# A change to a kernel

A Trainium2 kernel in Tile. Each change is traced through the code before it is run; then its result is given, and at the end why.

## The inputs

From the reference program:

~~~python
kernel_name = 'mk_cond_resid_d2_seqx_r8_4ef627'
~~~

The reference program's inputs, by name, type and shape:

~~~text
x: float32 [64, 32, 512]
itok_B_0_15: int32 [64]
itok_Bx16_0_63: int32 [64, 16]
itok_B_207_1644: int32 [64]
L0_cond_weights: float32 [16, 32, 32]
L1_cond_Wq: float32 [4096, 512]
L1_cond_Wk: float32 [1024, 512]
L1_cond_Wv: float32 [1024, 512]
L1_cond_Wo: float32 [512, 4096]
L1_cond_q_norm_w: float32 [128]
L1_cond_k_norm_w: float32 [128]
L1_cond_k_cache: float32 [64, 32, 8, 128]
L1_cond_v_cache: float32 [64, 32, 8, 128]
~~~

## The kernel

This version passes the check below. Parts that the changes do not touch are left out, as marked.

~~~python
import math
from collections import defaultdict
from contextlib import ExitStack
import numpy as np
import concourse.bass as bass
import concourse.tile as tile
from concourse import mybir
from concourse.masks import make_identity
from concourse._compat import with_exitstack
F32 = mybir.dt.float32
I32 = mybir.dt.int32
AF = mybir.ActivationFunctionType
ALU = mybir.AluOpType
AX = mybir.AxisListType
PSUM = bass.MemoryType.PSUM
DRAM = bass.MemoryType.DRAM
P = 128
B, S, HID = 64, 32, 512
D, HQ, HK = 128, 32, 8
REP = HQ // HK
PAGES, PSIZE, NPP = 64, 32, 16
L = NPP * PSIZE
LK = L + S
NCOND = 16
BT = P // S
NT = B // BT
NHH = 2
GH = HK // NHH
QH = GH * REP
KC = HID // P
VC = L // P
THETA = 10000.0
EPS = 1e-6
SCALE = 1.0 / math.sqrt(D)
NEG = -1e30
PSLOT = P // PSIZE
TWO_PI = 2.0 * math.pi
# ... lines 38 to 40 left out
ROUND = 12582912.0
PI_IN = 3.1415925
RAW = 3
SLABS = 2
KH = 3
KEEP = 2
WARM = 10
TRIG = 2
DEN_LOW, DEN_HIGH = 1e-15, 1e15
# ... lines 50 to 70 left out
):
    nc = tc.nc
    HD = D // 2
    const = ctx.enter_context(tc.tile_pool(name="const", bufs=1))
    dram = ctx.enter_context(tc.tile_pool(name="dram", bufs=1, space=DRAM))
# ... lines 76 to 79 left out
    cond_row = const.tile([1, NT, BT], I32, tag="cond", name="cond_row")
    lens_sb = const.tile([P, NT], I32, tag="lens", name="lens_sb")
    freq = const.tile([P, HD], F32, tag="freq", name="freq")
    norm_w = {}
    for name in ("q", "k"):
        norm_w[name] = const.tile([P, D], F32, tag=f"norm_{name}", name=f"norm_{name}")
    pages_sb = const.tile([B, NPP], I32, tag="pages", name="pages_sb")
    part_i = const.tile([P, 1], I32, tag="part_i", name="part_i")
    nc.gpsimd.iota(part_i, pattern=[[0, 1]], base=0, channel_multiplier=1)
    ident = const.tile([P, P], F32, tag="ident", name="ident")
    make_identity(nc, ident)
    row_i = const.tile([P, 1], I32, tag="row_i", name="row_i")
    nc.vector.tensor_scalar(row_i, part_i, S - 1, None, ALU.bitwise_and)
    row = const.tile([P, 1], F32, tag="row", name="row")
    nc.vector.tensor_copy(row, row_i)
    bds = [const.tile([P, P], F32, tag=f"bd{i}", name=f"bd{i}") for i in range(2)]
    for bd in bds:
        nc.vector.memset(bd, 0.0)
    part = const.tile([P, 1], F32, tag="part", name="part")
    nc.vector.tensor_copy(part, part_i)
    valid = const.tile([P, B, VC], F32, tag="valid", name="valid")
    v_row = const.tile([P, B * VC], I32, tag="v_row", name="v_row")
    pos = const.tile([P, NT], F32, tag="pos", name="pos")
    lens_all = const.tile([P, B], F32, tag="lens_all", name="lens_all")
    half_pi = const.tile([P, 1], F32, tag="half_pi", name="half_pi")
    minus_half = const.tile([P, GH], F32, tag="minus_half", name="minus_half")
    rden = const.tile([P, NT * BT, GH], F32, tag="rden", name="rden")
    counts = const.tile([P, NHH], F32, tag="counts", name="counts")
    def positions():
        nc.vector.memset(half_pi, math.pi / 2)
        nc.vector.memset(minus_half, -0.5)
        nc.vector.tensor_copy(pos, lens_sb)
        nc.vector.tensor_scalar(pos, pos, row, None, ALU.add)
    def reduced(t0, tmp):
        t1 = t0 + TRIG
# ... lines 115 to 122 left out
        nc.vector.tensor_scalar(turns, ang, 1.0 / TWO_PI, ROUND, ALU.mult, ALU.add)
        nc.vector.tensor_scalar(turns, turns, ROUND, None, ALU.subtract)
        nc.vector.scalar_tensor_tensor(red, turns, -C1, ang, ALU.mult, ALU.add)
        nc.vector.scalar_tensor_tensor(red, turns, -C2, red, ALU.mult, ALU.add)
        nc.vector.scalar_tensor_tensor(red, turns, -C3, red, ALU.mult, ALU.add)
        nc.vector.tensor_scalar(red, red, PI_IN, -PI_IN, ALU.min, ALU.max)
    def sines(trig, tmp):
        _, turns, red = (tmp[:, i, :] for i in range(3))
        nc.scalar.activation(trig[:, 1, :, :].rearrange("p t f -> p (t f)"), red, AF.Sin)
        nc.scalar.activation(turns, red, AF.Abs)
        nc.scalar.activation(
            trig[:, 0, :, :].rearrange("p t f -> p (t f)"),
            turns,
            AF.Sin,
            bias=half_pi,
            scale=-1.0,
        )
    def cached_rows(pages_at, lens_at):
        row2 = const.tile([P, 1], F32, tag="row2", name="row2")
        nc.vector.tensor_scalar(row2, row, float(NHH), None, ALU.mult)
        nc.vector.tensor_scalar(
            v_row, pages_at, float(PSIZE * NHH), row2, ALU.mult, ALU.add
        )
        nc.vector.tensor_copy(lens_all, lens_at)
        for c in range(VC):
            key = const.tile([P, 1], F32, tag=f"key{c}", name=f"key{c}")
            nc.vector.tensor_scalar_add(key, part, float(c * P))
            nc.vector.tensor_scalar(valid[:, :, c], lens_all, key, None, ALU.is_gt)
    def other_half(by):
        nc.gpsimd.tensor_scalar(v_row, v_row, by, None, ALU.add)
    x1t_d = [
        dram.tile([P, KC * P], F32, tag=f"x1t_d{t}", name=f"x1t_d{t}") for t in range(NT)
    ]
    acc_d = [dram.tile([P, HID], F32, tag=f"acc_d{t}", name=f"acc_d{t}") for t in range(NT)]
    rot_d = {
        (t, kind): dram.tile([P, 2 * D], F32, tag=f"rot_d{kind}{t}", name=f"rot_d{kind}{t}")
        for t in range(NT)
        for kind in "qk"
    }
    sums_d = [
        [
            dram.tile([P, 3, 2 * 512], F32, tag=f"sums_d{hh}{k}", name=f"sums_d{hh}{k}")
            for k in range(3)
        ]
        for hh in range(NHH)
    ]
    heads_d = [
        dram.tile([4, P, GH + 1, P], F32, tag=f"heads_d{n}", name=f"heads_d{n}")
        for n in range(NHH * NT)
    ]
    def run(exact):
        with ExitStack() as pools:
            steps_of(exact, pools)
    def steps_of(exact, pools):
        def pool(name, bufs, **kw):
            return pools.enter_context(
                tc.tile_pool(name=f"{name}_{int(exact)}", bufs=bufs, **kw)
            )
# ... lines 181 to 195 left out
        v_bufs = [
            wpool.tile([P, VC, GH, D + 1], F32, tag=f"v{i}", name=f"v{i}_{uid}")
            for i in range(2)
        ]
        vn_bufs = [
            wpool.tile([P, GH, D + 1], F32, tag=f"vn{i}", name=f"vn{i}_{uid}")
            for i in range(2)
        ]
        if exact:
            rows = wpool.tile([P, 4, GH + 1, P], F32, tag="rows", name=f"rows_{uid}")
        q_cols = wpool.tile([P, BT - 1, GH + 1, P], F32, tag="q_cols", name=f"q_cols_{uid}")
        q_last = [
            wpool.tile([P, GH + 1, P], F32, tag=f"q_last{i}", name=f"q_last{i}_{uid}")
# ... lines 209 to 212 left out
        def load_w(kind, hh, g=0, part=slice(0, 4), eng=nc.sync):
# ... lines 214 to 219 left out
            if part.start == 0:
                wt[kind, hh, g] = wpool.tile(
# ... lines 222 to 230 left out
        def load_parts(which, hh, at):
            if 0 <= at < 2 * len(which):
                kind, g = which[at // 2]
                load_w(kind, hh, g, slice(at % 2 * 2, at % 2 * 2 + 2))
        outputs = [("o", g) for g in range(GH)]
        def conditions(t, kind):
            _, number = nc.values_load_multi_w_load_instructions(
                cond_row[:, t, :],
                engines=[kind],
                min_val=0,
                max_val=NCOND - 1,
                skip_runtime_bounds_check_because="a batch's condition is one of those there are",
            )
            return number
        def load_cond_weights(t, eng=nc.sync, kind=mybir.EngineType.SP):
            number = conditions(t, kind)
            for i in range(BT):
                blk = slice(i * S, (i + 1) * S)
                eng.dma_start(
                    bds[t % 2][blk, blk],
                    w_cond.rearrange("(n s) e -> n s e", s=S)[bass.ds(number[i], 1)].rearrange(
                        "o s e -> (o s) e"
                    ),
                )
        last_k = []
        def load_k(hh, b, first_pages):
            k_raw = kv.tile([P, NPP, GH, PSIZE], F32, tag="k_t", name=f"k_t_{hh}_{b}_{uid}")
# ... lines 258 to 285 left out
        def fetch(n, c, **place):
            place = place or {"tag": "raw", "bufs": RAW}
            if c == 0 and n == NT * BT:
                other_half(1.0)
            b = n % (NT * BT)
            raw = work.tile([P, GH, D], F32, name=f"raw_{b}_{c}_{uid}", **place)
            nc.gpsimd.indirect_dma_start(
                out=raw.rearrange("p g d -> p (g d)"),
                out_offset=None,
                in_=vc,
                in_offset=bass.IndirectOffsetOnAxis(
# ... lines 297 to 300 left out
        def mask_v(b, c, raw):
            ok = valid[:, b, c : c + 1]
            nc.scalar.activation(v_bufs[b % 2][:, c, :, 0:D], raw, AF.Copy, scale=ok)
        def mask_ones(b):
            nc.gpsimd.tensor_copy(
                v_bufs[b % 2][:, :, :, D], valid[:, b, :].unsqueeze(2).to_broadcast([P, VC, GH])
            )
        class Step:
            def __init__(self, n):
                self.n, self.hh, self.t = n, n // NT, n % NT
                self.name = f"{n}_{uid}"
                self.pair, self.rows, self.rot = None, {}, {}
        def x1_a(st):
            tag, bufs = "acc", 2 if exact else 1
            if 0 < st.n < 6 and not exact:
                tag, bufs = "sums", 2
            elif st.n and not exact:
                tag = ("u2", "u3")[st.n % 2]
            st.acc = work.tile([P, HID], F32, tag=tag, name=f"acc_{st.name}", bufs=bufs)
            src = acc_d[st.t] if st.hh else x[st.t * P : (st.t + 1) * P, :]
            nc.sync.dma_start(st.acc, src)
        def x1_t(st):
            if st.hh:
                st.x1t = work.tile([P, KC, P], F32, tag="x1t", name=f"x1t_{st.name}", bufs=1)
                nc.sync.dma_start(st.x1t.rearrange("p c q -> p (c q)"), x1t_d[st.t])
        def x1_c(st):
            if st.hh:
                return
            pm = ps_p.tile([P, 512], F32, tag="pp", name=f"pmix_{st.name}")
            nc.tensor.matmul(pm, bds[st.t % 2], st.acc, start=True, stop=True)
            nc.vector.tensor_tensor(st.acc, pm, st.acc, ALU.add)
        def x1_b(st):
            if st.hh:
                return
            pm = ps_p.tile([P, KC, P], F32, tag="pp", name=f"px1t_{st.name}")
            for c in range(KC):
                nc.tensor.transpose(pm[:, c, :], st.acc[:, c * P : (c + 1) * P], ident)
            if st.pair is None:
                st.x1t = work.tile(
                    [P, KC, P], F32, tag="x1t" if exact else "u3", name=f"x1t_{st.name}", bufs=1
                )
            nc.scalar.copy(st.x1t, pm)
            if st.n or exact:
                keep_x1t(st, nc.scalar)
        def keep_x1t(st, eng):
            eng.dma_start(x1t_d[st.t], st.x1t.rearrange("p c q -> p (c q)"))
        def keep_x1(st, eng=nc.sync):
            eng.dma_start(acc_d[st.t], st.acc)
        trigs = {}
        def new_trig(t0):
            trig = spare.get(("trig", t0))
            if trig is None:
                trig = work.tile(
                    [P, 2, TRIG, HD], F32, tag="trig", name=f"trig{t0}_{uid}", bufs=1
                )
            trigs[t0 // TRIG] = trig
            return trigs[t0 // TRIG]
        def rot_tile(st, kind):
            table = work.tile([P, 2, 2, HD], F32, tag="rot", name=f"rot_{kind}_{st.name}", bufs=4)
            st.rot[kind] = table
            return table
        def rot_tables(st, kinds=("q", "k")):
            trig = trigs[st.t // TRIG]
            c, s = trig[:, 0, st.t % TRIG, :], trig[:, 1, st.t % TRIG, :]
            for kind in kinds:
                w, table = norm_w[kind], rot_tile(st, kind)
                w1, w2 = w[:, 0:HD], w[:, HD:D]
                nc.gpsimd.tensor_tensor(table[:, 0, 0, :], w1, c, ALU.mult)
                nc.gpsimd.tensor_tensor(table[:, 0, 1, :], w2, c, ALU.mult)
                nc.vector.scalar_tensor_tensor(
                    table[:, 1, 0, :], w2, -1.0, s, ALU.mult, ALU.mult
                )
                nc.gpsimd.tensor_tensor(table[:, 1, 1, :], w1, s, ALU.mult)
        def keep_rot(st, kind, eng=nc.sync):
            eng.dma_start(rot_d[st.t, kind], st.rot[kind].rearrange("p a e f -> p (a e f)"))
        def load_rot(st, kind):
            nc.sync.dma_start(rot_tile(st, kind).rearrange("p a e f -> p (a e f)"), rot_d[st.t, kind])
        def project(st, w, name):
            pp = ps_p.tile([P, 512], F32, tag="pp", name=name)
            for c in range(KC):
                nc.tensor.matmul(
                    pp, st.x1t[:, c, :], w[:, c, :], start=(c == 0), stop=(c == KC - 1)
                )
            return pp
        def squares(pp, name):
            sq = work.tile([P, 4, D], F32, tag="w2", name=f"sq_{name}", bufs=1)
            nc.scalar.activation(
                sq.rearrange("p h d -> p (h d)"), pp, AF.Square, scale=1.0 / math.sqrt(D)
            )
            return sq
        def norm_rope(st, pp, name, kind, sq, to=None):
            cw, sw = st.rot[kind][:, 0], st.rot[kind][:, 1]
            p4 = pp.rearrange("p (h e f) -> p h e f", h=4, e=2)
            r = work.tile([P, 4, 2, HD], F32, tag="w1", name=f"rope_{name}", bufs=1)
# ... lines 395 to 400 left out
            ms = small.tile([P, 4], F32, tag="ms", name=f"ms_{name}")
            nc.vector.tensor_reduce(ms, sq, AX.X, ALU.add)
            nc.vector.tensor_scalar_add(ms, ms, EPS)
            rs = small.tile([P, 4], F32, tag="rs", name=f"rs_{name}")
            nc.gpsimd.tensor_tensor(rs, ms, minus_half, ALU.pow)
            u = work.tile([P, 4, 2, HD], F32, tag="w2", name=f"ropeu_{name}", bufs=1)
# ... lines 407 to 415 left out
            nc.vector.tensor_tensor(
                rd if to is None else to, rd, rs.unsqueeze(2).to_broadcast([P, 4, D]), ALU.mult
            )
            return rd
        def transposed(rd, name):
            pt = ps_p.tile([P, 4, P], F32, tag="pp", name=f"pt_{name}")
            for h in range(4):
                nc.tensor.transpose(pt[:, h, :], rd[:, h, :], ident)
            return pt
        def columns(st, bt):
            return q_last[st.n % 2] if bt == BT - 1 else q_cols[:, bt]
        kept, in_slots = [], []
        def turn_rows(st, i, rd):
            part = work.tile([P, 4, P], F32, tag="slab", name=f"rows{i}_{st.name}", bufs=SLABS)
            nc.vector.transpose(
                part.rearrange("p k (h s) -> p h k s", h=4),
                rd.rearrange("p h (k d) -> p h k d", k=4),
            )
            nc.gpsimd.dma_start(heads_d[st.n][:, :, i, :].rearrange("k p c -> p k c"), part)
        def spread(st, b0, b1):
            src = heads_d[st.n].rearrange("k (b d) i c -> k d b (i c)", b=BT)
            to = q_last[st.n % 2].unsqueeze(1) if b0 == BT - 1 else q_cols
            to = to.rearrange("p b i c -> p b (i c)")
            for k in range(4):
                nc.sync.dma_start(to[k * S : (k + 1) * S], src[k][:, b0:b1, :])
        def by_tensor(st):
            return st.n < 2 or exact
        EARLY = {0: "z", 1: "u2", 2: "sums"}
        outputs_due, squared = [], []
        def finish(st, i, pp, name, kind):
            outputs_due.append((st, i, pp, name, kind))
            if not in_slots:
                square_next()
                norm_next()
        def square_next():
            if outputs_due and not squared:
                _, _, pp, name, _ = outputs_due[0]
                squared.append(squares(pp, name))
        def norm_next():
            if squared:
                st, i, pp, name, kind = outputs_due.pop(0)
                normed(st, i, pp, name, kind, squared.pop())
        def normed(st, i, pp, name, kind, sq):
            if by_tensor(st):
                if exact:
                    to = rows[:, :, i, :]
                else:
                    tag = EARLY.get(i, "slab")
                    to = work.tile(
# ... lines 465 to 474 left out
        def to_columns(st, i, copy=nc.scalar.copy):
            pt = transposed(st.rows[i], f"{i}_{st.name}")
            p4 = pt.rearrange("p h (b s) -> p b h s", b=BT)
            n = BT - 1
            copy(q_cols[:, :, i, :].rearrange("p b (h s) -> p b h s", h=4), p4[:, 0:n])
            copy(columns(st, n)[:, i, :].rearrange("p (h s) -> p h s", h=4), p4[:, n])
        def k_a(st):
            name = f"k_{st.name}"
            finish(st, GH, project(st, wt["k", st.hh, 0], f"pp_{name}"), name, "k")
        def k_b(st):
            to_columns(st, GH)
        def v_a(st):
            v_copy(st, v_product(st))
        def v_product(st):
            return project(st, wt["v", st.hh, 0], f"pp_v_{st.name}")
        def new_v(st):
            st.vn = vn_bufs[st.n % 2]
            return st.vn[:, :, 0:D]
        def v_copy(st, pp):
            nc.scalar.copy(new_v(st), pp.rearrange("p (g d) -> p g d", g=GH))
        def q_a(st, g):
            name = f"q_{st.name}_{g}"
            finish(st, g, project(st, wt["q", st.hh, g], f"pp_{name}"), name, "q")
        def q_b(st, g):
            to_columns(st, g)
        SETS = [(("q", 0), ("q", 1)), (("q", 2), ("q", 3)), (("k", 0), ("v", 0))]
        A11, A12, A21, A22, S1, S2, S4 = range(7)
        S3 = A21
        class Pair:
            def __init__(self, m):
                self.both = steps[2 * m], steps[2 * m + 1]
                self.hh, self.name = self.both[0].hh, f"{m}_{uid}"
                for st in self.both:
                    st.pair = self
        def pair_x(pair):
            pair.x = work.tile([P, 7, 2, P], F32, tag="x", name=f"x_{pair.name}", bufs=1)
            for i, st in enumerate(pair.both):
                st.x1t = pair.x[:, 2 * i : 2 * i + 2].rearrange("p a c q -> p (a c) q")
        def load_x(pair):
            for i, st in enumerate(pair.both):
                nc.sync.dma_start(st.x1t.rearrange("p c q -> p (c q)"), x1t_d[st.t])
        def sums_x(pair, which=(0, 1)):
            a = lambda i: pair.x[:, i].rearrange("p c q -> p (c q)")
            if 0 in which:
                nc.vector.tensor_tensor(a(S1), a(A21), a(A22), ALU.add)
                nc.vector.tensor_tensor(a(S2), a(S1), a(A11), ALU.subtract)
            if 1 in which:
                nc.vector.tensor_tensor(a(S4), a(A12), a(S2), ALU.subtract)
                nc.vector.tensor_tensor(a(S3), a(A11), a(A21), ALU.subtract)
        def halves(hh, k):
            w0, w1 = (wt[kind, hh, g] for kind, g in SETS[k])
            flat = lambda w, i: w[:, 2 * i : 2 * i + 2, :].rearrange("p c e -> p (c e)")
            return flat(w0, 0), flat(w0, 1), flat(w1, 0), flat(w1, 1)
        def sums_tile(name):
            return work.tile([P, 2 * 512], F32, tag="sums", name=name, bufs=2)
        made = {}
        def sums_w(hh, k):
            b11, _, b12, b22 = halves(hh, k)
            nc.vector.tensor_tensor(b12, b12, b11, ALU.subtract)
            t2, t3 = (sums_tile(f"t{i}_{hh}{k}") for i in (2, 3))
            nc.vector.tensor_tensor(t2, b22, b12, ALU.subtract)
            nc.vector.tensor_tensor(t3, t2, b11, ALU.subtract)
            made[hh, k] = t2, t3
        def sums_w4(hh, k):
            for i, t in enumerate(made[hh, k]):
                nc.sync.dma_start(sums_d[hh][k][:, i, :], t)
            t2 = made[hh, k][0]
            nc.vector.tensor_tensor(t2, halves(hh, k)[1], t2, ALU.subtract)
            kept.append(lambda: nc.sync.dma_start(sums_d[hh][k][:, 2, :], t2))
            return t2
        def load_sums(pair, k, i):
            t = sums_tile(f"t{i + 2}_{pair.name}_{k}")
            nc.sync.dma_start(t, sums_d[pair.hh][k][:, i, :])
            pair.t[k, i] = t
        def products(pair, k, first, late_v):
            s0, s1 = pair.both
            e0, e1 = SETS[k]
            name = f"{k}_{pair.name}"
            flat = lambda t: t.rearrange("p h d -> p (h d)")
            def product(bank, i, w, start=False):
                for c in range(2):
                    nc.tensor.matmul(
                        bank,
                        pair.x[:, i, c, :],
                        w[:, c * 512 : (c + 1) * 512],
                        start=start and c == 0,
                        stop=c == 1,
                        skip_group_check=not start,
                    )
            def bank(what):
                return ps_p.tile([P, 512], F32, tag="pp", name=f"{what}_{name}")
            def temp(what):
                return work.tile([P, 512], F32, tag=what, name=f"{what}_{name}", bufs=1)
            def add(to, a, b):
                nc.vector.tensor_tensor(to, a, b, ALU.add)
            def done(st, e, src):
                kind, g = e
                finish(st, g if kind == "q" else GH, src, f"{kind}{g}_{st.name}", kind)
            t = {}
            def p1_p6():
                t[2] = made[pair.hh, k][0] if first else pair.t[k, 0]
                b11, t["b21"], t[1], t["b22"] = halves(pair.hh, k)
                t["a"], t["b"] = bank("pa"), bank("pb")
                product(t["a"], A11, b11, True)
                t["z"] = temp("z")
                nc.scalar.copy(t["z"], t["a"])
                product(t["b"], S2, t[2], True)
                t["u2"] = temp("u2")
                add(t["u2"], t["b"], t["z"])
                if first:
                    t[4] = sums_w4(pair.hh, k)
            def p5_p2():
                t["c"] = bank("pc")
                product(t["c"], S1, t[1], True)
                t["u3"] = temp("u3")
                add(t["u3"], t["c"], t["z"])
                product(t["a"], A12, t["b21"])
                done(s0, e0, t["a"])
            p4 = lambda a: a.rearrange("p (g d) -> p g d", g=GH)
            def p3_p7():
                product(t["c"], S4, t["b22"])
                if e1[0] == "v":
                    add(new_v(s0), p4(t["u2"]), p4(t["c"]))
                else:
                    add(t["u2"], t["c"], t["u2"])
                    done(s0, e1, t["u2"])
                product(t["b"], S3, made[pair.hh, k][1] if first else pair.t[k, 1])
                if e1[0] == "v" and late_v is None:
                    add(new_v(s1), p4(t["u3"]), p4(t["b"]))
                else:
                    add(t["u3"], t["b"], t["u3"])
                    if e1[0] == "v":
                        late_v.append(lambda: nc.scalar.copy(new_v(s1), p4(t["u3"])))
                    else:
                        done(s1, e1, t["u3"])
            def p4_last():
                if not first:
                    t[4] = pair.t[k, 2]
                product(t["b"], A22, t[4])
                add(t["z"], t["b"], t["z"])
                done(s1, e0, t["z"])
            return p1_p6, p5_p2, p3_p7, p4_last
        def out_proj(st, part, halfway=None):
            if part.start == 0:
                st.po = ps_p.tile([P, HID], F32, tag="pp", name=f"pout_{st.name}")
# ... lines 620 to 629 left out
            if part.stop == QH:
                nc.vector.tensor_tensor(st.acc, st.po, st.acc, ALU.add)
                if exact or st is steps[-1]:
                    store(st)
        def store(st):
            nc.sync.dma_start(
                out[st.t * P : (st.t + 1) * P, :] if st.hh else acc_d[st.t], st.acc
            )
        def reload(st):
            st.acc = work.tile([P, HID], F32, tag="acc", name=f"res_{st.name}", bufs=1)
            nc.sync.dma_start(st.acc, acc_d[st.t])
        def new_ot(st):
            st.ot = act.tile([P, QH, P], F32, tag="ot", name=f"ot_{st.name}", bufs=1)
        class Batch:
            def __init__(self, st, bt, first_pages=NPP):
                self.st, self.bt = st, bt
                self.n = st.n * BT + bt
                self.name = f"{st.name}_{bt}"
                self.b = st.t * BT + bt
                self.k_raw, self.pages_left = load_k(st.hh, self.b, first_pages)
                self.k, self.pr = {}, {}
                self.v_t = v_bufs[self.b % 2]
            def fill(self, c):
                mask_v(self.b, c, raws.pop((self.n, c)))
                if c == 0:
                    mask_ones(self.b)
        def queries(ba, g):
            return columns(ba.st, ba.bt)[:, g, :]
        def head_keys(ba, g, eng=None):
            k = spare.get(("kh", ba.n, g))
            if k is None:
                k = work.tile([P, L], F32, tag="kh", name=f"kh_{ba.name}_{g}", bufs=KH)
            k = k.rearrange("p (j r) -> p j r", r=PSIZE)
            if eng is nc.scalar:
                nc.scalar.copy(k, ba.k_raw[:, :, g, :])
            else:
                last["dve"] = nc.vector.tensor_copy(k, ba.k_raw[:, :, g, :]).ins
            ba.k[g] = k.rearrange("p j r -> p (j r)")
        def scores(ba, g):
            ps = ps_s.tile([P, VC, P], F32, tag="ps", name=f"ps_{ba.name}_{g}")
# ... lines 670 to 678 left out
            if pr is None:
                pr = work.tile([P, VC * P], F32, tag="pr", name=f"pr_{ba.name}_{g}", bufs=2)
# ... lines 681 to 683 left out
        def new_scores(st):
            ps = ps_p.tile([P, GH, P], F32, tag="pp", name=f"psn_{st.name}")
            for g in range(GH):
                for bt in range(BT):
                    own = slice(bt * S, (bt + 1) * S)
                    nc.tensor.matmul(
                        ps[own, g, :],
                        columns(st, bt)[:, GH, g * S : (g + 1) * S],
                        columns(st, bt)[:, g, :],
                        start=True,
                        stop=True,
                    )
            st.pn = work.tile([P, GH, P], F32, tag="pn", name=f"pn_{st.name}", bufs=1)
            nc.scalar.activation(st.pn, ps, AF.Exp, scale=SCALE)
        def new_values(st, g0):
            if g0 == 0:
                st.nv = work.tile(
                    [P, BT, GH, D + 1], F32, tag="nv", name=f"nv_{st.name}", bufs=1
                )
            pv = [
                ps_p.tile([P, 2, D + 1], F32, tag="pp", name=f"pnv_{st.name}_{g0}_{bt}")
# ... lines 705 to 718 left out
        def values(ba, g):
            if g % 2 == 0:
                ba.po = ps_o.tile([P, 2, D + 1], F32, tag="po", name=f"po_{ba.name}_{g}")
# ... lines 722 to 729 left out
            if g == 1:
                ba.o = work.tile(
# ... lines 732 to 737 left out
            if g % 2:
                both = slice(g - 1, g + 1)
                t = ba.st.nv[:, ba.bt, both, :]
                nc.vector.tensor_tensor(t, ba.po, t, ALU.add)
                rd = rden[:, ba.b, both]
                nc.vector.reciprocal(rd, t[:, :, D])
                nc.vector.tensor_tensor(
                    ba.o[:, both, :],
                    t[:, :, 0:D],
                    rd.unsqueeze(2).to_broadcast([P, 2, D]),
                    ALU.mult,
                )
        def turn(ba, heads=slice(0, GH)):
            nc.vector.transpose(
                ba.st.ot[:, heads.start * REP : heads.stop * REP, ba.bt * S : (ba.bt + 1) * S],
                ba.o[:, heads, :].rearrange("p g (j d) -> p (g j) d", d=S),
            )
        def exact_batch(ba, key_no):
            st, bt = ba.st, ba.bt
            vn_b = kv.tile([S, GH, D + 1], F32, tag="vn_b", name=f"vn_b_{ba.name}")
            nc.scalar.dma_start(vn_b, st.vn[bt * S : (bt + 1) * S, :, :])
            mask = kv.tile([P, LK], F32, tag="mask", name=f"mask_{ba.name}")
# ... lines 760 to 762 left out
            for g in range(GH):
                name = f"{ba.name}_{g}"
                q = queries(ba, g)
                ps = ps_s.tile([P, LK], F32, tag="ps", name=f"ps_{name}")
# ... lines 767 to 776 left out
                p = work.tile([P, LK], F32, tag="sm", name=f"sm_{name}")
                nm = small.tile([P, 1], F32, tag="nm", name=f"nm_{name}")
# ... lines 779 to 781 left out
                den = small.tile([P, 1], F32, tag="den", name=f"den_{name}")
                nc.scalar.activation(p, p, AF.Exp, bias=nm, scale=-1.0, accum_out=den)
                rd = small.tile([P, 1], F32, tag="rd", name=f"rd_{name}")
                nc.vector.reciprocal(rd, den)
                nc.vector.tensor_scalar(p, p, rd, None, ALU.mult)
                pt = ps_t.tile([P, VC, P], F32, tag="pt", name=f"ppt_{name}")
                for c in range(VC):
                    nc.tensor.transpose(pt[:, c, :], p[:, c * P : (c + 1) * P], ident)
                po = ps_o.tile([P, 2, P], F32, tag="po", name=f"po_{name}")
                nc.tensor.transpose(po[0:S, 1, :], p[:, L:LK], ident)
                pts = work.tile([P, VC + 1, P], F32, tag="pts", name=f"pts_{name}")
# ... lines 793 to 806 left out
        spare = {}
        steps = [Step(n) for n in range(NHH * NT)]
        if not exact:
            nc.scalar.dma_start(cond_row, cond.rearrange("(i s) t -> s t i", s=S)[0:1])
# ... lines 811 to 813 left out
        if exact:
            nc.gpsimd.memset(vn_bufs[0], 0.0)
            nc.gpsimd.memset(vn_bufs[1], 0.0)
            key_no = wpool.tile([P, LK], F32, tag="key_no", name="key_no")
            key_no_i = work.tile([P, LK], I32, tag="sm", name="key_no_i")
# ... lines 819 to 821 left out
            for st in steps:
# ... lines 823 to 828 left out
                if not st.hh:
                    load_cond_weights(st.t)
                x1_a(st)
                x1_t(st)
                x1_c(st)
                x1_b(st)
                if st.t % TRIG == 0:
                    tmp = work.tile([P, 3, TRIG * HD], F32, tag="w1", name=f"ang_{st.name}", bufs=1)
# ... lines 837 to 849 left out
            return
        first, second = steps[0:2]
        x1_a(first)
        w_all = work.tile([S, NCOND, S], F32, tag="pr", name="w_all", bufs=2)
        nc.sync.dma_start(w_all, w_cond.rearrange("(n s) e -> s n e", s=S))
# ... lines 855 to 859 left out
        early = work.tile([P, 7 * 2 * P], F32, tag="x", name="early", bufs=1)
# ... lines 861 to 868 left out
        load_w("v", 0)
        x1_a(second)
        def keep_warm(n):
            warm = ps_p.tile([P, P], F32, tag="pp", name="warm")
            for _ in range(n):
                nc.tensor.matmul(warm, ident, ident, start=True, stop=True)
# ... lines 875 to 886 left out
        trig = work.tile([P, 3, TRIG * HD], F32, tag="w1", name="trig0", bufs=1)
# ... lines 888 to 896 left out
        trig = work.tile([P, 3, TRIG * HD], F32, tag="w1", name="trig1", bufs=1)
# ... lines 898 to 900 left out
        table = small.tile([P, 1], F32, tag="rs", name="table")
# ... lines 902 to 921 left out
        after = Batch(first, 2)
# ... lines 923 to 956 left out
        in_slots.append(True)
        pairs = [Pair(m) for m in range(2, NHH * NT // 2)]
        for pair in pairs:
            pair.t = {}
        plan, ahead = defaultdict(list), defaultdict(list)
        def at(n, slot, *work_of):
            plan[n, slot].extend(work_of)
        def classic(st, n, v_at):
            at(n, 2, lambda: rot_tables(st))
            at(n, 3, lambda: k_a(st))
            for kind in "qk":
                at(n, 3, lambda kind=kind: keep_rot(st, kind, nc.gpsimd))
            for g in range(GH):
                at(n, 4 + g, lambda g=g: q_a(st, g))
            at(n, v_at, lambda: v_a(st))
        def input_of(st, n, load, weights, mix, turned_at):
            at(weights[0], weights[1], lambda: load_cond_weights(st.t))
            at(load[0], load[1], lambda: x1_a(st))
            at(n, mix, lambda: x1_c(st))
            at(n, turned_at, lambda: x1_b(st), lambda: kept.append(lambda: keep_x1(st)))
        def set_of(pair, k, n, slots, first, late_v):
            for slot, work_of in zip(slots, products(pair, k, first, late_v)):
                at(n, slot, work_of)
        def spread_of(st, last_cols):
            ahead[st.n - 1, BT - 1].append(lambda: spread(st, 0, BT - 1))
            last = lambda: spread(st, BT - 1, BT)
            if last_cols is None:
                ahead[st.n - 1, BT - 1].append(last)
            else:
                at(st.n - 1, last_cols, last)
        def angles_of(m, n, slot):
            def angles():
                tmp = work.tile([P, 3, TRIG * HD], F32, tag="w1", name=f"ang{m}", bufs=1)
                reduced(m * TRIG, tmp)
                sines(new_trig(m * TRIG), tmp)
            at(n, slot, angles)
        def tables_of(pair, kind, n, slot):
            for i, st in enumerate(pair.both):
                if st.hh:
                    at(n, slot, lambda st=st: load_rot(st, kind))
                else:
                    at(n, slot + i, lambda st=st: rot_tables(st, kind))
                    at(n, slot + i, lambda st=st: keep_rot(st, kind, nc.gpsimd))
# ... lines 1000 to 1002 left out
        for g in range(GH):
            at(0, 4 + g, lambda g=g: q_a(second, g))
        at(0, 12, lambda: to_columns(second, GH), lambda: to_columns(second, 0, by_vector))
        at(0, 13, lambda: v_a(second), lambda: to_columns(second, 1, by_vector))
        at(
            0,
            14,
            lambda: to_columns(second, 2, by_vector),
            lambda: to_columns(second, 3, by_vector),
        )
        input_of(steps[2], 0, (-1, 0), (-1, 0), 14, 15)
        classic(steps[2], 1, 13)
        input_of(steps[3], 1, (1, 11), (1, 6), 14, 15)
        classic(steps[3], 2, 8)
        spread_of(steps[2], 14)
        at(2, 13, lambda: spread(steps[3], 0, BT - 1))
        at(2, 14, lambda: spread(steps[3], BT - 1, BT))
        for pair in pairs:
            s0, s1 = pair.both
            n = s0.n - 2
            early, fresh = n == 2, n == 2 or s0.n == NT
            if early:
                at(2, 3, lambda pair=pair: pair_x(pair))
                input_of(s0, 2, (1, 15), (1, 15), 4, 5)
                input_of(s1, 2, (2, 4), (2, 2), 6, 7)
                at(2, 8, lambda pair=pair: sums_x(pair))
                angles_of(2, 1, 9)
                tables_of(pair, "q", 2, 8)
                tables_of(pair, "k", 3, 7)
            else:
                at(n - 1, 12, lambda pair=pair: pair_x(pair))
                at(n, 2, lambda pair=pair: sums_x(pair, (0,)))
                at(n, 3, lambda pair=pair: sums_x(pair, (1,)))
                if pair.hh:
                    at(n - 1, 12, lambda pair=pair: load_x(pair))
                    tables_of(pair, "q", n - 1, 14)
                    tables_of(pair, "k", n, 2)
                else:
                    if n == 4:
                        input_of(s0, n - 1, (n - 1, 12), (n - 1, 6), 14, 15)
                        input_of(s1, n - 1, (n - 1, 12), (n - 1, 7), 14, 15)
                    else:
                        input_of(s0, n - 1, (n - 1, 10), (n - 1, 6), 12, 13)
                        input_of(s1, n - 1, (n - 1, 11), (n - 1, 7), 14, 15)
                    angles_of(s0.n // 2, n - 1, 9)
                    tables_of(pair, "q", n, 1)
                    tables_of(pair, "k", n, 4)
            late_v = None if early else []
            if early:
                where = [(0, 2, (10, 11, 12, 13)), (1, 3, (4, 5, 6, 7)), (2, 3, (9, 10, 11, 12))]
            else:
                where = [
                    (0, n, (4, 6, 8, 9)),
                    (2, n, (11, 12, 13, 14)),
                    (1, n + 1, (4, 6, 8, 11)),
                ]
                at(n + 1, 4, lambda late_v=late_v: late_v.pop()())
            for k, m, slots in where:
                set_of(pair, k, m, slots, fresh, late_v)
                if fresh:
                    before = 1 if early or k == 2 else 2
                    at(m, slots[0] - before, lambda pair=pair, k=k: sums_w(pair.hh, k))
                    continue
                early_two = {
                    0: [((n - 1, 10), plan), ((n - 1, BT - 1), ahead)],
                    2: [((n, 9), plan), ((n, 10), plan)],
                    1: [((n + 1, 0), ahead), ((n + 1, 0), ahead)],
                }[k]
                for i, (place, which) in enumerate(early_two):
                    which[place].append(lambda pair=pair, k=k, i=i: load_sums(pair, k, i))
                third = lambda pair=pair, k=k: load_sums(pair, k, 2)
                if k == 2:
                    ahead[n, BT - 1].append(third)
                else:
                    at(m, slots[0] + 1, third)
            if early:
                at(3, 14, lambda st=s0: spread(st, 0, BT - 1), lambda st=s0: spread(st, BT - 1, BT))
            else:
                spread_of(s0, None)
            spread_of(s1, 10)
        for j in range(4):
            g, i = j // 2, j % 2
            at(NT - 4, 10 + j, lambda g=g, i=i: load_parts([("q", g)], 1, i))
            at(NT - 3, 12 + j, lambda g=g, i=i: load_parts([("q", 2 + g)], 1, i))
            kind = "kv"[g]
            at(NT - 3, j, lambda kind=kind, i=i: load_parts([(kind, 0)], 1, i))
        def count(hh):
            rd = rden.rearrange("p n g -> p (n g)")
            good = work.tile([P, NT * BT * GH], F32, tag="w1", name=f"good{hh}", bufs=1)
            nc.vector.tensor_scalar(good, rd, DEN_LOW, None, ALU.is_ge)
            nc.vector.scalar_tensor_tensor(good, rd, DEN_HIGH, good, ALU.is_le, ALU.mult)
            nc.vector.tensor_reduce(counts[:, hh : hh + 1], good, AX.X, ALU.add)
        stores, copied = [], 2 * GH
        valued, turned = (batch, GH - 1), [batch]
        new_ot(first)
        batch, later = later, after
        unfilled = [(later, c) for c in range(VC)]
        def next_values():
            ba, c = unfilled.pop(0)
            ba.fill(c)
            n, c = ba.n + (c + RAW) // VC, (c + RAW) % VC
            if n < NHH * NT * BT:
                fetch(n, c)
        x1_a(steps[2])
        load_cond_weights(2)
        for part in (3, 4, 5):
            load_parts(outputs, 0, part)
        out_parts = [{8: (0, 1), 9: (2, 3)}, {5: (0,), 7: (1,), 9: (2,), 10: (3,)}]
        second_outputs = {
            (0, 10): (0,),
            (1, 2): (1,),
            (1, 4): (2,),
            (1, 5): (3, 4),
            (1, 6): (5, 6),
            (1, 7): (7,),
        }
        for st in steps:
            for bt in range(0 if st.n else 1, BT):
                this, after = batch, None
                for piece in ahead.get((st.n, bt), ()):
                    piece()
                n = st.n * BT + bt + 2
                if n < NHH * NT * BT:
                    after = Batch(steps[n // BT], n % BT, NPP // 2 if bt == BT - 1 else NPP)
                    unfilled += [(after, c) for c in range(VC)]
                for g in range(GH):
                    slot = bt * GH + g
                    if st.n or slot > GH:
                        scores(this, g)
                    while copied <= min(this.n * GH + g + KH, NHH * NT * BT * GH - 1):
                        head_keys(this if copied // GH == this.n else later, copied % GH)
                        copied += 1
                    norm_next()
                    if slot == 0:
                        new_scores(st)
                    if slot in (1, 3):
                        new_values(st, slot - 1)
                    if slot < GH and valued is not None:
                        values(*valued)
                    while stores and stores[0][0] <= st.n * BT * GH + slot:
                        stores.pop(0)[1]()
                    for piece in plan.get((st.n, slot), ()):
                        piece()
                    stores += [(st.n * BT * GH + slot + KEEP, keep) for keep in kept]
                    kept.clear()
                    if slot == 3 and st.n > 1:
                        reload(steps[st.n - 1])
                    for part in out_parts[st.n > 3].get(slot, ()) if st.n else ():
                        out_proj(steps[st.n - 1], slice(part * GH, (part + 1) * GH))
                    if slot == 10:
                        if st.n:
# ... lines 1154 to 1157 left out
                    if slot == 13 and st.n:
                        store(steps[st.n - 1])
                    if slot == 13:
                        for load in after.pages_left if after else ():
                            load()
                    if slot == 1 and st.n == NT:
                        count(0)
                    if st.n == 1 and slot in (4, 5):
                        load_parts(outputs, 0, slot + 2)
                    for part in second_outputs.get((st.n - NT, slot), ()):
                        load_parts(outputs, 1, part)
                    if slot == 14 and st is steps[-1]:
                        reload(st)
                    for _ in range({1: 0, GH: 2}.get(slot, 1)):
                        if unfilled and (g or unfilled[0][0] is this):
                            next_values()
                    if slot >= GH and valued is not None:
                        values(*valued)
                    valued = this, g
                    if g == 1 and bt in (0, BT - 1):
                        for ba in turned:
                            turn(ba)
                        turned = []
                    square_next()
                turned.append(this)
                batch, later = later, after
        turn(turned[0], slice(0, 2))
        values(*valued)
        turn(turned[0], slice(2, GH))
        def in_range():
            count(NHH - 1)
            ones = small.tile([P, 1], F32, tag="rs", name="ones")
            nc.vector.memset(ones, 1.0)
            total = small.tile([P, 1], F32, tag="ms", name="total")
            nc.vector.tensor_reduce(total, counts, AX.X, ALU.add)
            pc = ps_p.tile([1, 1], F32, tag="pp", name="pcount")
            nc.tensor.matmul(pc, total, ones, start=True, stop=True)
            nc.vector.tensor_scalar(
                redo, pc, float(P * NHH * NT * BT * GH), None, ALU.not_equal
            )
        out_proj(steps[-1], slice(0, QH), in_range)
        opening.close()
    redo = const.tile([1, 1], I32, tag="redo", name="redo")
# ... lines 1201 to 1205 left out
def _laid_out(i):
    c = np.ascontiguousarray
    by_token = lambda a: c(np.repeat(a, S).reshape(NT, P).T)
    bt = i["itok_Bx16_0_63"]
    return {
# ... lines 1211 to 1231 left out
def kernel(**inputs):
# ... lines 1233 to 1236 left out
    for name, a in _laid_out({k: np.asarray(v) for k, v in inputs.items()}).items():
        arrays[f"in_{name}_dram"] = a
        args.append(
            nc.dram_tensor(
# ... lines 1241 to 1243 left out
    args.append(nc.dram_tensor("out_0_dram", (B * S, HID), F32, kind="ExternalOutput").ap())
# ... lines 1245 to 1249 left out
~~~

## The check

Each version is built for the chip and then run in the instruction-level simulator with its race detector on. The run must end, and the outputs must be finite and agree with the reference within bounds. A version can fail by a data race, a semaphore race, a deadlock, NaN or inf, wrong values, a read of memory that it has not written, or a refusal by the build. The simulator fills memory that was never written with NaN and refuses most reads of bytes that still belong to an earlier tile. Tile gives a tile its slot at its first write; tiles of one tag take their slots in the order in which the code first writes them, while other ready work may be reordered; a deadlock over slots is found when the kernel is built.

## Change 1, to the kernel above

~~~diff
--- before.py
+++ after.py
@@ -971,7 +971,8 @@
             at(n, v_at, lambda: v_a(st))
         def input_of(st, n, load, weights, mix, turned_at):
             at(weights[0], weights[1], lambda: load_cond_weights(st.t))
-            at(load[0], load[1], lambda: x1_a(st))
+            if load:
+                at(load[0], load[1], lambda: x1_a(st))
             at(n, mix, lambda: x1_c(st))
             at(n, turned_at, lambda: x1_b(st), lambda: kept.append(lambda: keep_x1(st)))
         def set_of(pair, k, n, slots, first, late_v):
@@ -1014,9 +1015,8 @@
         classic(steps[2], 1, 13)
         input_of(steps[3], 1, (1, 11), (1, 6), 14, 15)
         classic(steps[3], 2, 8)
-        spread_of(steps[2], 14)
-        at(2, 13, lambda: spread(steps[3], 0, BT - 1))
-        at(2, 14, lambda: spread(steps[3], BT - 1, BT))
+        spread_of(steps[2], None)
+        spread_of(steps[3], None)
         for pair in pairs:
             s0, s1 = pair.both
             n = s0.n - 2
@@ -1039,12 +1039,13 @@
                     tables_of(pair, "k", n, 2)
                 else:
                     if n == 4:
-                        input_of(s0, n - 1, (n - 1, 12), (n - 1, 6), 14, 15)
-                        input_of(s1, n - 1, (n - 1, 12), (n - 1, 7), 14, 15)
+                        input_of(s0, n - 1, None, (n - 1, 6), 14, 15)
+                        input_of(s1, n - 1, None, (n - 1, 7), 14, 15)
+                        ahead[n - 1, BT - 1] += [lambda st=st: x1_a(st) for st in pair.both]
                     else:
                         input_of(s0, n - 1, (n - 1, 10), (n - 1, 6), 12, 13)
                         input_of(s1, n - 1, (n - 1, 11), (n - 1, 7), 14, 15)
-                    angles_of(s0.n // 2, n - 1, 9)
+                    angles_of(s0.n // 2, n - 1, 5)
                     tables_of(pair, "q", n, 1)
                     tables_of(pair, "k", n, 4)
             late_v = None if early else []
@@ -1107,14 +1108,22 @@
         load_cond_weights(2)
         for part in (3, 4, 5):
             load_parts(outputs, 0, part)
+        norm_slots = {
+            (0, 0): (7, 9, 10, 11, 14),
+            (1, 0): (2, 7, 9, 10, 13),
+            (0, 1): (7, 9, 10, 11, 14),
+            (1, 1): (2, 7, 9, 10, 12),
+            (0, 2): (),
+        }
         out_parts = [{8: (0, 1), 9: (2, 3)}, {5: (0,), 7: (1,), 9: (2,), 10: (3,)}]
         second_outputs = {
-            (0, 10): (0,),
-            (1, 2): (1,),
-            (1, 4): (2,),
-            (1, 5): (3, 4),
-            (1, 6): (5, 6),
-            (1, 7): (7,),
+            (0, 8): (0,),
+            (0, 10): (1, 2),
+            (0, 12): (3,),
+            (0, 14): (4,),
+            (1, 1): (5,),
+            (1, 2): (6,),
+            (1, 3): (7,),
         }
         for st in steps:
             for bt in range(0 if st.n else 1, BT):
@@ -1132,7 +1141,8 @@
                     while copied <= min(this.n * GH + g + KH, NHH * NT * BT * GH - 1):
                         head_keys(this if copied // GH == this.n else later, copied % GH)
                         copied += 1
-                    norm_next()
+                    if st.n < 4 or slot in norm_slots[st.n % 2, st.hh]:
+                        norm_next()
                     if slot == 0:
                         new_scores(st)
                     if slot in (1, 3):
@@ -1178,7 +1188,9 @@
                         for ba in turned:
                             turn(ba)
                         turned = []
-                    square_next()
+                    nn, ns = divmod(st.n * BT * GH + slot + 1, BT * GH)
+                    if nn < 4 or ns in norm_slots[nn % 2, nn // NT]:
+                        square_next()
                 turned.append(this)
                 batch, later = later, after
         turn(turned[0], slice(0, 2))
~~~

### Trace

1. Hunks in the diff's order:
 - `input_of` skips the x1_a plan entry when `load` is None.
 - `spread_of(steps[2], None)` and `spread_of(steps[3], None)` move writes of q_cols and q_last to `ahead[1,3]` and `ahead[2,3]`.
 - For n == 4, `x1_a` of steps 6 and 7 (tags u2, u3) goes to `ahead[3,3]`.
 - `angles_of(..., n - 1, 9)` becomes slot 5 (tags w1, trig).
 - `norm_slots` is new, and `second_outputs` loads the "o" weights of half 1 at other slots.
 - `norm_next` and `square_next` are gated from step 4 on, which touches the lifetimes of pp, z, u2, u3, w1, w2, slab and rot.

2. Constants: BT = 128//32 = 4, NT = 16, 32 steps, 16 slots a step, pairs with s0 = 4, 6, ..., 30 and n = s0 - 2. `bt == 3` starts at slot 12, and its `ahead` pieces run before that slot's norm.

3. Does the gate lose an output? For a non-early pair the `done` calls fall as follows.
 - Step n: slot 6 (s0 q0), 8 (s0 q1, s1 q1), 9 (s1 q0), 12 (s0 k), 14 (s1 k).
 - Step n+1: 6 (s0 q2), 8 (s0 q3, s1 q3), 11 (s1 q2).
 - That is 6 + 4 = 10; the norm slots are 5 + 5 = 10.
 - Even: 7 takes s0 q0, 9 s0 q1, 10 s1 q1, 11 s1 q0, 14 s0 k. Odd: 2 takes s1 k, 7 s0 q2, 9 and 10 the two q3, 13 (or 12 in half 1) s1 q2.
 - The square runs at the end of the slot before, when the output has already been queued: for odd slot 12 it runs at the end of slot 11, after the plan there. No output is left over.

4. The transition: is the queue empty when step 4 begins? The early pair's last `done` is at (3,12), squared at its end, normed at (3,13). `(4,0)` is not in the set, so nothing is squared then. Last trip: after slot 15 of step 31, divmod gives nn = 32, ns = 0 and key `(0, 2)`, which exists and is empty. No KeyError arises.

5. Compared with one norm per slot, only three norms move: s0 k from 13 to 14, s1 k from 15 to (n+1,2), and s1 q2 from 12 to 13 in half 0.
 - s0 k reads bank `t["a"]` of tag pp. The next new pp bank in an even step after `p5_p2` at slot 12 is `new_scores` at (n+1,0), past the norm. The pool's count is left out, but its demand in that window does not grow.
 - s1 k reads z, and the next z is written at (n+1,4).
 - s1 q2 reads z, next written at (n+2,4).
 - z of k=0 is normed at slot 11 before the plan of slot 11 writes the next z.

6. u2 and u3 at the odd step: s0 q3 is normed at 9, s1 q3 at 10, both before the plan. `x1_a` for the next pair writes u2 at 10 and u3 at 11, after them.

7. Does a spread read heads_d before its rows are written? s0: its last norm is (n+1,9), and `ahead[n+1,3]` is at slot 12. s1: its last norm is (n+1,13) at the latest, and its spreads are `ahead[n+2,3]` and (n+2,10). Every row comes first. `normed` is partly left out; `turn_rows` shows the store into a tracked DRAM tile.

8. Steps 2 and 3: `classic` puts k_a at slot 3 and q_a at 4 to 7, so the norms end at 8. The spread at slot 12 follows. q_cols at that point: `scores` for bt 0 to 2 ended at slot 11, and bt 3 reads q_last[step % 2]. Step 2 writes q_last[0], last read in step 0; step 3 writes q_last[1], last read in step 1. These are ordered writes over finished readers.

9. x1_a of steps 6 and 7 at `ahead[3,3]`: u2 and u3 of the early k=2 set are written at (3,9) and (3,10) and read last in `p3_p7` at (3,11) by the two `new_v` adds. `late_v` is None there, so no later copy reads u3. `st.acc` exists before x1_c at (3,14). `lambda st=st` binds each step, and `+=` on a defaultdict entry extends the list. The `if load:` guard avoids indexing None.

10. second_outputs: step 16 runs out_proj of step 15 at slots 5, 7, 9, 10 with half-0 weights. Loads: (16,8) part 0; (16,10) parts 1, 2, coded after out_proj's part 3; (16,12) 3; (16,14) 4; (17,1) 5; (17,2) 6; (17,3) 7. Step 17 first uses half 1 at slot 5, by when all eight halves have been coded. The tags in `load_w` and the mapping in `out_proj` are left out; at slot 8 group 0's product of slot 5 is already coded. The old products all end by slot 10 without needing the new weights.

11. rot (4 slots): the order in a pair is s0q, s1q, s0k, s1k. In half 1 the next q tables load at (n+1,14); s1 q2 is normed at 12 there, and at (13,14) and (15,14) after slot 13. The delayed s1 k ends at (n+1,2), while its slot is wanted at (n+1,14) or later. No table is taken early.

12. The angles: tag trig has bufs=1. For n ≥ 6 the new trig is written at (n-1,5); the previous pair's k tables read the old one at (n-2,4) and (n-2,5). These come first.

13. For n = 4 the order turns round. `angles_of(3, 3, 5)` writes the new trig at (3,5), but the early pair has `tables_of(pair, "k", 3, 7)`, so trig 2 is read by `rot_tables` at (3,7) and (3,8). Before, slot 9 came after both. Is this stale data? `trigs` keeps tiles by t0 // TRIG, so `trigs[2]` is still the old tile object, and the new tile gets its slot only after the old one's readers. The question becomes one of deadlock.

14. Following the wait: `sines` on ScalarE waits for `rot_tables` k of steps 4 and 5. The angles' tmp holds w1 (bufs=1) until `sines`, so the norm at (3,6) waits for it as well. For a cycle, those k tables would have to wait on that norm or on later work.
 - They read norm_w and trig 2, made at (1,9).
 - They write rot tiles in the order s3q, s3k, s4q, s5q, s4k, s5k, so they take the slots of s3q and s3k.
 - Step 3's norms end at (2,8), with earlier w1 tiles, and the half-0 rot stores are issued at (2,3).
 - So the k tables depend on nothing from (3,5) on. They are ready work that may go ahead on GpSimd and VectorE, after which sines, tmp and the norm follow. The dependence graph has no cycle.

15. Could rot's own order force one? s4q and s5q were first written at (2,8) and (2,9), before s4k and s5k, and their readers need not finish for the slots of s3q and s3k. Nor does `keep_rot` at (3,7), which only reads the table. No closing edge appears.

16. The moved operations keep their engines and operand shapes, and no tile size grows, so space and operand legality stay as they were. w1 at (16,1) for `count(0)` lies away from a norm slot.

17. Weighing: lifetimes and order hold everywhere but for the trig inversion in steps 13 to 15, which is the riskiest new access. It is closed by `tables_of(pair, "k", 3, 7)` depending only on trig 2 and free rot slots. The remaining risk is a build that cannot move those tables ahead of the blocked sines, which would end in a deadlock. The forecast is a pass.

Verdict before the run: it passes the check (chance of passing: 70 in 100).

### Result

The version deadlocked.

~~~text
DeadlockException: Deadlock detected!
Tile raw_14_3_x0_3433 (needed by I-3436, InstDMACopy from kernel.py::292) is waiting for a slot of tag 'raw' of pool 'work_0' (bufs=3); all of that tag's slots are held by raw_14_0_x0_3310, raw_14_1_x0_3387, raw_14_2_x0_3392.
Tile trig6_x0_3427 (needed by I-3428, InstActivation from kernel.py::131) is waiting for a slot of tag 'trig' of pool 'work_0' (bufs=1); all of that tag's slots are held by trig4_x0_1983.
Tile k_t_0_16_x0_3561 (needed by I-3595, InstDMACopy from kernel.py::269) is waiting for a slot of tag 'k_t' of pool 'kv_0' (bufs=2); all of that tag's slots are held by k_t_0_14_x0_3127, k_t_0_15_x0_3314.
If the tiles on a line above must be live at the same time, raise bufs= for their tag or give some of them another tag.
  line 1257, in kernel: with tile.TileContext(nc) as tc:
~~~

## Trying a fix

The message's second line says that trig6, first written by a ScalarE Sin (I-3428), waits for the one trig slot, held by trig4. `angles_of(s0.n // 2, n - 1, 5)` puts that write at (3,5) for n == 4, but trig4 is still read by `tables_of(pair, "k", 3, 7)` at (3,7) and (3,8). Step 14 saw no cycle, and it left out raw. After the plan of slot 5, `next_values` codes `mask_v` of raw_14_0 on ScalarE, then the GpSimd fetch of raw_14_3 (I-3436). Likely the mask stays behind Sin, the fetch waits for the mask, and the tables' GpSimd products stay behind the fetch. The k_t_0_16 line is likely a follower. Trig6 must be written after (3,8). Slot 9 gives that; pairs with n of 6 or more read trig by (n-2,5) and keep slot 5.

~~~diff
--- before.py
+++ after.py
@@ -1046,5 +1046,5 @@
                         input_of(s0, n - 1, (n - 1, 10), (n - 1, 6), 12, 13)
                         input_of(s1, n - 1, (n - 1, 11), (n - 1, 7), 14, 15)
-                    angles_of(s0.n // 2, n - 1, 5)
+                    angles_of(s0.n // 2, n - 1, 9 if n == 4 else 5)
                     tables_of(pair, "q", n, 1)
                     tables_of(pair, "k", n, 4)
~~~

Trig6 is then coded after both k tables, as in the passing kernel, and before its own readers at (4,1). Step 3 is not gated, so its w1 use at slot 9 is also the old one. No tile or count is added. The risk is a second fault hidden by this stop, in the gated norms, the earlier `x1_a` loads or the weight loads of step 16; their recount from printed lines shows no other inversion. Chance of passing: 84 in 100.

The patched version passed the check.

The run confirms that slot 9 for n == 4 cures the fault; it does not prove the inferred `raw` link, and the patched version was not run on a chip. It gives up the move to slot 5 for that pair. "Trig6 must be written after (3,8)" is too strong: the k tables could be moved to (3,4) instead, untested. "pairs with n of 6 or more read trig by (n-2,5)" means the previous pair's reads. No other place shows the slip.

## Why change 1 failed

The rule that decides the case comes from the check's text: a tile gets its slot at its first write, in code order within its tag. With bufs=1, that write waits for every reader of the previous tile, including readers coded later. Such a reader must be able to run while the write is blocked, so where its engine's order is fixed, as by `tc.manual_schedule`, work queued on its engine counts as well as its data. Before the change, slot 9 stood behind both k tables of the early pair, so trig6's wait for trig4 did not point forward in the code.

On a chip. The build stops while the instructions are being ordered, so no program exists and nothing reaches a chip.

The trace in hindsight. Step 13 found the inversion correctly; step 14 dismissed it: "So the k tables depend on nothing from (3,5) on." It assumed that data dependences and rot slots alone decide whether the tables may go ahead, and step 15 closed on "No closing edge appears" after looking only at rot. Neither step counted the work coded between the blocked write and the reads on the same engines as holding up the reads. Step 17's claim that the tables depend only on trig 2 and free rot slots falls with it. The inversion could be read from `angles_of` against `tables_of(pair, "k", 3, 7)`.

Step 12 holds for pairs with n ≥ 6, and the patched version keeps slot 5 for them. Step 3's sums hold. Step 17 named this deadlock as the remaining risk but ranked it below a pass.

To carry over. When a change moves the first write of a tile earlier in code order, list every reader of the tile whose slot it needs (with bufs=1, the previous tile of that tag) for each trip, special first trips included. A reader coded after the new write can deadlock the build; it does so when that reader cannot run while the write is blocked, for example, where the order on the engines is fixed as by `tc.manual_schedule`, when the blocked engine has later work that must free a slot for which the reader's engine waits.
